# A change to a kernel

A Trainium2 kernel in raw Bass. Each change is traced through the code before it is run; then its result is given, and at the end why.

## The inputs

From the reference program:

~~~python
kernel_name = 'mk_gnn_resnorm_d1_gnn_r8_4a25e2'
_drawn_inputs = setup_inputs
def setup_inputs(seed: int=0):
    np.random.seed(seed)
    _w = jnp.asarray
    def _rec_inputs():
        import jax
        import jax.numpy as jnp
        _gk = jax.random.key(seed)
        x = -0.0005121 + 1.001 * jax.random.normal(jax.random.fold_in(_gk, 1), (12500, 64), jnp.float32)
        src = jax.random.randint(jax.random.fold_in(_gk, 2), (400000,), 0, 12500, jnp.int32)
        dst = jnp.minimum((12500 * jax.random.uniform(jax.random.fold_in(_gk, 3), (400000,)) ** 2.0).astype(jnp.int32), 99999)
        _o = jnp.argsort(dst, stable=True)
        src = src[_o]
        dst = dst[_o]
        edge_attr_64 = -8.16379e-05 + 0.999858 * jax.random.normal(jax.random.fold_in(_gk, 12), (400000, 64), jnp.float32)
        return (x, src, dst, edge_attr_64)
    x, src, dst, edge_attr_64 = _rec_inputs()
    def _L0_gnn_setup():
        import jax, jax.numpy as jnp
        import numpy as np
        N_NODES = 6250
        N_EDGES = 200000
        HID = 64
        key = jax.random.key(seed)
        ks = jax.random.split(key, 8)
        node_feat = jax.random.normal(ks[0], (N_NODES, HID), dtype=jnp.float32)
        edge_feat = jax.random.normal(ks[1], (N_EDGES, HID), dtype=jnp.float32)
        src = jax.random.randint(ks[2], (N_EDGES,), 0, N_NODES, dtype=jnp.int32)
        dst = jax.random.randint(ks[3], (N_EDGES,), 0, N_NODES, dtype=jnp.int32)
        s1 = 1.0 / np.sqrt(HID)
        s2 = 1.0 / np.sqrt(2 * HID)
        W1 = jax.random.uniform(ks[4], (HID, 2 * HID), jnp.float32, -s1, s1)
        b1 = jax.random.uniform(ks[5], (2 * HID,), jnp.float32, -s1, s1)
        W2 = jax.random.uniform(ks[6], (2 * HID, HID), jnp.float32, -s2, s2)
        b2 = jax.random.uniform(ks[7], (HID,), jnp.float32, -s2, s2)
        return {'node_feat': node_feat, 'edge_feat': edge_feat, 'src': src, 'dst': dst, 'W1': W1, 'b1': b1, 'W2': W2, 'b2': b2}
    _L0_gnn_all = _L0_gnn_setup()
    _L0_gnn_in = {k: v for k, v in _L0_gnn_all.items() if k in ('W1', 'b1', 'W2', 'b2')}
    del _L0_gnn_all
    return {'x': x, 'src': src, 'dst': dst, 'edge_attr_64': edge_attr_64, 'L0_gnn_W1': _L0_gnn_in['W1'], 'L0_gnn_b1': _L0_gnn_in['b1'], 'L0_gnn_W2': _L0_gnn_in['W2'], 'L0_gnn_b2': _L0_gnn_in['b2']}
def setup_inputs(seed=0):
    import zlib
    import numpy as np
    out = dict(_drawn_inputs(seed))
    spreads = {}
    factors = {'L0_gnn_b1': 3.143}
    for name, (base, spread) in spreads.items():
        noise = np.random.default_rng([zlib.crc32(name.encode()), seed]).standard_normal(out[name].shape)
        drawn = base * np.exp(spread * noise) if base else spread * noise
        out[name] = jnp.asarray(drawn.astype(out[name].dtype))
    for name, factor in factors.items():
        out[name] = (out[name] * factor).astype(out[name].dtype)
    return out
~~~

## The kernel

This version passes the check below. Parts that the changes do not touch are left out, as marked.

~~~python
import math
import numpy as np
from collections import namedtuple
from contextlib import ExitStack
import concourse.bass as bass
from concourse import mybir
P = 128
LN_EPS = 1e-5
PARTS = 3
TOP = 256
CROWS = 86
SLOT = 12
FINE = 16
RARE = 1e-7
Unit = namedtuple("Unit", "first width nodes block row passes")
Slot = namedtuple("Slot", "group col n width key_cols pieces")
Piece = namedtuple("Piece", "unit at cols opens closes")
def rare_above(mean, cap):
    if mean >= cap:
        return False
    term, total, k = math.exp(-mean + (cap + 1) * math.log(mean) - math.lgamma(cap + 2)), 0.0, cap + 1
    while term > 1e-30:
        total, k = total + term, k + 1
        term *= mean / k
    return total <= RARE
def plan(n_nodes, n_edges, counted, hi):
    before = lambda n: n_edges * math.sqrt(min(n, n_nodes) / n_nodes)
    spread = lambda e: math.sqrt(e * (1 - e / n_edges))
# ... lines 29 to 31 left out
    def runs(n, w):
        d, t = before(n + w) - before(n), 1
        while not rare_above(d, P * t - (FINE - 1)):
            t += 1
        return t
    units, windows, n, block, row, made = [], [], 0, 0, 0, 0
    while n < end:
        best = None
# ... lines 40 to 44 left out
        _, w, nodes, ts = best
# ... lines 46 to 61 left out
    slots, at = [], 0
# ... lines 63 to 76 left out
    groups = -(-at // P)
    ranges = []
    for g in range(groups):
        low, high = windows[g * P][0], windows[min(at, g * P + P) - 1][0]
        a = math.floor((before(low) - 5.5 * spread(before(low))) / FINE) - 1
        b = math.ceil((before(high) + 5.5 * spread(before(high))) / FINE) + 1
        ranges.append((max(0, a), min(counted // FINE, b)))
    return units, slots, windows, ranges
def narrow_chunks(n_nodes, n_edges, chunk, wide, most):
    before = lambda n: n_edges * math.sqrt(min(n, n_nodes) / n_nodes)
    count = 0
    while count < most:
        at = chunk * (count + 1)
        node = math.ceil(n_nodes * ((at + 5.5 * math.sqrt(at * (1 - at / n_edges))) / n_edges) ** 2)
        mean = before(node + wide) - before(node + 1)
        tail = mean - chunk
        if tail <= 0 or math.exp(-tail * tail / (2 * mean)) > RARE:
            break
        count += 1
    return count
def in_sixteens(rows):
    return (0, rows // 16 * 16), (rows // 16 * 16, rows)
def within(value, top):
    return value if isinstance(value, int) else value.with_bounds(min_val=0, max_val=top)
def timeline(units, slots, groups, gathered, counted):
    cost = [x.n * (67 + 51 * x.width) + 290 for x in slots]
    S, total = len(slots), sum(cost)
    FIRST, LAST = 45.0, 20.0 + 6.45 * gathered + 1.4 * groups
    begin, run = [], 0
    for c in cost:
        begin.append(FIRST + (LAST - FIRST) * run / total)
        run += c
    chunk = (LAST - 20.0) / gathered
    gathers_at = [[] for _ in range(S + 1)]
    s = 0
    for g in range(5 * gathered):
        while s < S and begin[s] < 20.0 + chunk * g / 5:
            s += 1
        gathers_at[s].append(divmod(g, 5))
    pairs = [(20.0 + chunk * (k + 2) + 5.0, "gather", k) for k in range(0, gathered - 1, 2)]
    pairs += [(42.0 + (LAST - 42.0) * (i + 1.) / counted, "count", i) for i in range(0, counted - 1, 2)]
    pairs.sort()
    jobs_at = [[] for _ in range(S + 1)]
    s = 0
    for q, (t, kind, i) in enumerate(pairs):
        while s < S and begin[s] < t:
            s += 1
        jobs_at[s] += [(2 * q, kind, i), (2 * q + 1, kind, i + 1)]
    kind, i = ("gather", gathered - 1) if gathered % 2 else ("count", counted - 1)
    jobs_at[S].append((2 * len(pairs), kind, i))
    return gathers_at, jobs_at
def build(nc, x, src, dst, edge_attr, w1, b1, w2, b2, out):
    f32, i32, i16, bf16 = mybir.dt.float32, mybir.dt.int32, mybir.dt.int16, mybir.dt.bfloat16
    f16 = mybir.dt.float16
    ALU, ACT, AX = mybir.AluOpType, mybir.ActivationFunctionType, mybir.AxisListType
    N, D = x.shape
    E = src.shape[0]
    HID = w1.shape[1]
    TILES = 5
    CHUNK = P * TILES
    NCH = E // CHUNK
    ROWS = NCH // TILES
    ROW = TILES * CHUNK
    RT = TILES * TILES
    CCH = CROWS * TILES
    GCH = NCH - CCH
    assert NCH % 2 == 1
    COUNTED = CCH * CHUNK
    assert NCH * CHUNK == E and ROWS * TILES == NCH and ROWS <= P
    SHIFT = 6
    WIN = 1 << SHIFT
    NWIN = -(-N // WIN)
    SLIM = WIN // 2
    NARROW_ROWS = narrow_chunks(N, E, CHUNK, SLIM, CCH) // TILES
    width_of = lambda kind, i: SLIM if kind == "count" and (i | 1) < NARROW_ROWS * TILES else WIN
    HI = -(-N // P)
    LOG_P = P.bit_length() - 1
    FH = 8
    FN = FH * P
    FB = N // FN
    FREST = HI - FB * FH
    LAST = N - (HI - 1) * P
    AGG = max(HI * P, N + WIN)
    assert FB % 2 == 0 and FREST == 2 and FREST * P <= 512
    FINES = ROW // FINE
    CFINE = CROWS * FINES
    UNITS, SLOTS, WINDOWS, RANGES = plan(N, E, COUNTED, HI)
    NU, NS, GROUPS = len(UNITS), len(SLOTS), len(RANGES)
    BLOCKS = UNITS[-1].block + 1
    assert UNITS[-1].first + UNITS[-1].nodes <= N and BLOCKS >= 4 and GROUPS <= P
    SPAN = max(b - a for a, b in RANGES)
    REC = 3 * FINE
    RUN = P // FINE
    PAD = max(0, max(RANGES[r // P][1] + RUN * j + RUN for r, (_, _, j) in enumerate(WINDOWS)) - CFINE)
    assert PAD <= 5 * P
    DENSE = [u for u, x in enumerate(UNITS) if max(x.passes) * P > TOP]
    single = lambda g: len({(w, j) for _, w, j in WINDOWS[g * P:g * P + P]}) == 1 and all(
        n - m == w for (m, w, _), (n, _, _) in zip(WINDOWS[g * P:g * P + P], WINDOWS[g * P + 1:g * P + P]))
    LISTED = next(g for g in range(GROUPS) if all(single(k) for k in range(g, GROUPS)))
    LIST = LISTED * P
    EVEN = [(a, b) for a in range(LISTED, GROUPS) for b in range(a + 1, GROUPS + 1)
            if all(WINDOWS[g * P][:2] == (WINDOWS[a * P][0] + (g - a) * P * WINDOWS[a * P][1], WINDOWS[a * P][1]) for g in range(a, b))
            and (a == LISTED or WINDOWS[a * P][1] != WINDOWS[a * P - 1][1]) and (b == GROUPS or WINDOWS[b * P][1] != WINDOWS[b * P - 1][1])]
    assert [g for a, b in EVEN for g in range(a, b)] == list(range(LISTED, GROUPS)) and LISTED >= 2
    BLOCK_UNITS = [[u for u, x in enumerate(UNITS) if x.block == b] for b in range(BLOCKS)]
    BLOCK_ROWS = [sum(UNITS[u].nodes for u in us) for us in BLOCK_UNITS]
    BLOCK_NODE = [UNITS[us[0]].first for us in BLOCK_UNITS]
    UNIT_END = {p.unit: s for s, x in enumerate(SLOTS) for p in x.pieces if p.closes}
    BLOCK_END = [UNIT_END[us[-1]] for us in BLOCK_UNITS]
    PIECES = [(s, k) for s, x in enumerate(SLOTS) for k in range(len(x.pieces))]
    SLOT_PIECES = [sum(len(x.pieces) for x in SLOTS[:s + 1]) for s in range(NS)]
    UNIT_PIECES = {SLOTS[s].pieces[k].unit: n + 1 for n, (s, k) in enumerate(PIECES)}
    BANKS = 3
    GROUP_FIRST = [next(s for s, x in enumerate(SLOTS) if x.group == g) for g in range(GROUPS)]
    GROUP_LAST = [max(s for s, x in enumerate(SLOTS) if x.group == g) for g in range(GROUPS)]
    GATHERS_AT, JOBS_AT = timeline(UNITS, SLOTS, GROUPS, GCH, CCH)
    PLACE = {(kind, i): place for jobs in JOBS_AT for place, kind, i in jobs}
    at_slots = lambda pairs: {s: [g for t, g in pairs if t == s] for s in {t for t, _ in pairs}}
    EARLY_GROUPS = 2
    later = range(EARLY_GROUPS, GROUPS)
    SEARCH_LOAD = at_slots([(max(0, GROUP_FIRST[g] - 18), g) for g in later])
    SEARCH = at_slots([(max(0, GROUP_FIRST[g] - 11), g) for g in later])
    SUBTRACT = at_slots([(max(0, GROUP_FIRST[g] - 6), g) for g in later])
    TURN_TABLE = at_slots([(max(0, GROUP_FIRST[g] - 5), g) for g in later])
    MULTIPLY, TURN_SUMS, ADD_SUMS = {}, {}, {}
# ... lines 202 to 211 left out
    BY_PE = GCH // 6 * 2
    assert BY_PE % 2 == 0 and BY_PE <= GCH
    XC = PARTS * D + 1
    LAG = 4
    OSLOTS = 3
    RING = 3
    TABLES = 3
    GSLOTS, XSLOTS, CSLOTS = 4, 6, 6
# ... lines 220 to 222 left out
    x_v = x[0:(HI - 1) * P, :].rearrange("(h p) f -> p h f", p=P)
    src_c = src.rearrange("(c p j) -> c p j", p=P, j=TILES)
    out_v = out[0:(HI - 1) * P, :].rearrange("(h p) f -> p h f", p=P)
    record_dram = nc.dram_tensor("edge_records", (CFINE + PAD, REC), i16, kind="Internal").ap()
    most_dram = nc.dram_tensor("fine_most", (CFINE,), i16, kind="Internal").ap()
    chunk_dram = nc.dram_tensor("chunk_rows", (2, NCH), i32, kind="Internal").ap()
    with ExitStack() as ctx:
        def sb(name, shape, dt=f32):
            return ctx.enter_context(nc.sbuf_tensor(name, shape, dt))
        def sem(name):
            return ctx.enter_context(nc.semaphore(name))
# ... lines 234 to 252 left out
        onehot = [sb(f"onehot{s}", [P, 2 * TILES * WIN]) for s in range(OSLOTS)]
        oh_lo = [sb(f"oh_lo{k}", [P, SLOT * P], bf16) for k in range(RING)]
# ... lines 255 to 259 left out
        most_b = [sb(f"most_b{k}", [P, SPAN], i16) for k in range(2)]
        less_b = sb("less_b", [P, SPAN], bf16)
        found = [sb(f"found{k}", [P, 1]) for k in range(2)]
        run_at = [sb(f"run_at{k}", [P, 1], i32) for k in range(2)]
        node_t = sb("node_t", [P, GROUPS])
        node_key = sb("node_key", [P, GROUPS])
        run_t = sb("run_t", [P, GROUPS])
        sums = sb("sums", [P, XC])
        most = sb("most", [ROWS, FINES], i16)
        least = sb("least", [ROWS, TILES])
        chunk_most = sb("chunk_most", [ROWS, TILES])
# ... lines 271 to 288 left out
        stage = x_parts[0:ROWS, 0:HI * PARTS * D].bitcast(f32)
        src_f, hi = stage[:, 0:ROW], stage[0:CROWS, ROW:2 * ROW]
        record_out = counts[0][0:CROWS, 0:FINES * REC].bitcast(f32).rearrange("t (b k) -> t b k", k=REC // 2)
        pad_out = onehot[0][:, 0:5 * REC // 2]
        node_list, run_list = (counts[1][0:1, k * LIST:(k + 1) * LIST].bitcast(i16) for k in range(2))
        assert 2 * LIST <= HI * P - 2 * D and LISTED <= ROWS
        list_i = [onehot[1][0:LISTED, k * P // 2:(k + 1) * P // 2].bitcast(i16) for k in range(2)]
        list_f = [onehot[1][0:LISTED, (k + 1) * P:(k + 2) * P] for k in range(2)]
        XH = HI // 2
# ... lines 298 to 309 left out
        counted_ps = ctx.enter_context(nc.psum_tensor("counted_ps", [P, 2048], f32))
# ... lines 311 to 315 left out
        chunk_ps = [ctx.enter_context(nc.psum_tensor(f"chunk_ps{k}", [P, 512], f32)) for k in range(2)]
        sums_ps = ctx.enter_context(nc.psum_tensor("sums_ps", [P, 512], f32))
        turn_ps = ctx.enter_context(nc.psum_tensor("turn_ps", [P, 512], f32))
        consts_made, lists_made, idents_made = sem("consts_made"), sem("lists_made"), sem("idents_made")
        evens_made = sem("evens_made")
# ... lines 321 to 323 left out
        step, most_made, rel_made, records_made, chunk_made = (sem("step"), sem("most_made"), sem("rel_made"),
                                                               sem("records_made"), sem("chunk_made"))
        src_copied, src_scaled, wide_seen = sem("src_copied"), sem("src_scaled"), sem("wide_seen")
        turned = {n: sem(f"turned_{n}") for n in ("idx", "rel")}
        taken = {n: sem(f"taken_{n}") for n in ("idx", "rel")}
        most_out, records_out, chunk_out_done, chunk_rows_in = (sem("most_out"), sem("records_out"), sem("chunk_out_done"),
                                                                sem("chunk_rows_in"))
        x_pad, x_ones = sem("x_pad"), sem("x_ones")
        parted = [[sem(f"parted{h}_{k}") for k in range(PARTS)] for h in range(2)]
        rest = [sem("rest0"), sem("rest1")]
        b2_parted, b2_rest = sem("b2_parted"), sem("b2_rest")
        agg_zeroed, degrees_zeroed, over_zeroed = sem("agg_zeroed"), sem("degrees_zeroed"), sem("over_zeroed")
        most_in = [sem("most_in0"), sem("most_in1")]
        searched, run_ready = sem("searched"), sem("run_ready")
# ... lines 338 to 359 left out
        TURNED = {"idx": (in_chunk(src_f), [count_ps[0][:, 0:512], count_ps[0][:, 512:1024]], 4),
                  "rel": (in_chunk(rel), chunk_ps, 4)}
        def turns(name):
            _, banks, per = TURNED[name]
            for g, k in enumerate(range(0, RT, per)):
                n = min(per, RT - k)
                yield k, n, banks[g % 2][:, 0:n * ROWS].rearrange("p (k t) -> p k t", k=n)
        NTURNS = {name: len(list(turns(name))) for name in TURNED}
        ADDED = {}
# ... lines 369 to 378 left out
        ALL_ADDED = len(ADDED)
# ... lines 380 to 383 left out
        LISTS = 0
        runs_of = []
# ... lines 386 to 393 left out
                    runs_of[-1] = runs_of[-1][0], runs_of[-1][1] + 1, w, t
                else:
                    runs_of.append((r, 1, w, t))
        NLISTS, EVENS = 2 * len(runs_of), len(EVEN) + 1
        CONSTS = 10
        assert sum(n * t for _, n, _, t in runs_of) == LIST
        @block.sync
        def _(sp):
# ... lines 402 to 404 left out
            def load_gathered(k):
                s = k % GSLOTS
                sp.dma_start(gmsg[:, s * TILES * D:(s + 1) * TILES * D], edge_v[CCH + k]).then_inc(gin[s], 16)
            def load_counted(i):
                s = i % CSLOTS
                sp.dma_start(cmsg[:, s * TILES * D:(s + 1) * TILES * D], edge_v[i]).then_inc(cin[s], 16)
            def load_most(g):
                a, b = RANGES[g]
                if g >= 2:
                    sp.wait_ge(searched, g - 1)
                sp.dma_start(most_b[g % 2][:, 0:b - a],
                             most_dram[a:b].rearrange("(o n) -> o n", o=1).broadcast_to([P, b - a])).then_inc(most_in[g % 2], 16)
            sp.wait_ge(consts_made, 1)
            sp.dma_start(record_dram[CFINE:CFINE + PAD, :].rearrange("(a b) k -> a (b k)", b=1),
                         pad_out[0:PAD, 0:REC // 2].bitcast(i16)).then_inc(records_out, 16)
            sp.wait_ge(most_made, 1)
            for a, b in in_sixteens(CROWS):
                sp.dma_start(most_dram[a * FINES:b * FINES].rearrange("(t k) -> t k", k=FINES), most[a:b, :]).then_inc(most_out, 16)
            sp.wait_ge(lists_made, NLISTS)
            for k, of in enumerate((node_list, run_list)):
                sp.dma_start(list_i[k], of.rearrange("o (g p) -> o g p", g=LISTED)).then_inc(lists_moved, 16)
            sp.wait_ge(most_out, 32)
            for g in range(EARLY_GROUPS):
                load_most(g)
            for k in range(2):
# ... lines 430 to 432 left out
            for a, b in in_sixteens(CROWS):
                sp.dma_start(record_dram[a * FINES:b * FINES, :].rearrange("(t b) k -> t (b k)", b=FINES),
                             counts[0][a:b, 0:FINES * REC].bitcast(i16)).then_inc(records_out, 16)
            for k in range(2, GSLOTS):
                load_gathered(k)
# ... lines 438 to 472 left out
            def load_x(b, k):
                sp.dma_start(x_res[k], x_v[:, bass.ds(within(b * FH, (FB - 1) * FH), FH), :]).then_inc(x_res_in[k], 16)
            sp.wait_ge(hid_summed, 1)
            load_x(0, 0)
            load_x(1, 1)
            def store(b, k):
                sp.wait_ge(out_ready, b + 1)
                sp.dma_start(out_v[:, bass.ds(within(b * FH, (FB - 1) * FH), FH), :], outb[k]).then_inc(stored[k], 16)
            with sp.Fori(0, FB - 2, 2) as b:
                for k in range(2):
# ... lines 483 to 495 left out
        @block.gpsimd
        def _(pool):
            nc.gpsimd.memset(pad_out, 1.0e7).then_inc(consts_made, 1)
            nc.gpsimd.memset(ident[:, :], 0.0).then_inc(idents_made, 1)
            pool.wait_ge(idents_made, 1)
            nc.gpsimd.affine_select(out=ident[:, :], in_=ident[:, :], compare_op=ALU.not_equal, fill=1.0, base=0,
                                    pattern=[[-1, P]], channel_multiplier=1).then_inc(idents_made, 1)
            def iota(to, pattern, base, done, by_row=0):
                nc.gpsimd.iota(to, pattern=pattern, base=base, channel_multiplier=by_row,
                               allow_small_or_imprecise_dtypes=True).then_inc(done, 1)
            nc.gpsimd.memset(zeros_b[:, :], 0.0).then_inc(consts_made, 1)
            nc.gpsimd.memset(below_half[:, :], -(P - 1) / (2.0 * P)).then_inc(consts_made, 1)
            iota(iota_row[:, :], [[1, WIN]], 0, consts_made)
            iota(iota_key[:, :], [[1, 4 * HI]], 1, consts_made)
            iota(iota_lo[:, :], [[1, P]], 0, consts_made)
            nc.gpsimd.memset(ones_b[:, :], 1.0).then_inc(consts_made, 1)
            nc.gpsimd.memset(eps[:, :], LN_EPS).then_inc(consts_made, 1)
            nc.gpsimd.memset(less_top[:, :], -float(TOP)).then_inc(consts_made, 1)
            nc.gpsimd.memset(zero[:, :], 0.0).then_inc(consts_made, 1)
            for r, n, w, t in runs_of:
                iota(node_list[:, r:r + n * t], [[w, n], [0, t]], WINDOWS[r][0], lists_made)
                iota(run_list[:, r:r + n * t], [[0, n], [RUN, t]], 0, lists_made)
            for a, b in EVEN:
                iota(node_t[:, a:b], [[P * WINDOWS[a * P][1], b - a]], WINDOWS[a * P][0], evens_made, WINDOWS[a * P][1])
            nc.gpsimd.memset(run_t[:, LISTED:], 0.0).then_inc(evens_made, 1)
            nc.gpsimd.memset(ones_f[:, :], 1.0).then_inc(signs_made, 1)
            nc.gpsimd.memset(signs[:, :], 0.0).then_inc(signs_made, 1)
            nc.gpsimd.memset(degrees[:, :], 0.0).then_inc(degrees_zeroed, 1)
            nc.gpsimd.memset(over[:, len(DENSE):], 0.0).then_inc(over_zeroed, 1)
            nc.gpsimd.memset(x_all[:, (HI - 1) * D:], 0.0).then_inc(x_pad, 1)
            def gather(k, j):
                t = k % XSLOTS
                if k >= XSLOTS and j == 0:
                    if k - XSLOTS < BY_PE:
                        pool.wait_ge(summed, PLACE["gather", k - XSLOTS] + 1)
                    else:
                        pool.wait_ge(mixed, (k - XSLOTS - BY_PE) // 2 + 1)
                at, of = t * TILES + j, k * TILES + j
                pool.indirect_dma_start(xmsg[:, at * D:(at + 1) * D], None, x,
                                        bass.IndirectOffsetOnAxis(ap=idx_t[:, of:of + 1], axis=0)
                                        ).then_inc(gathered[t], 16)
            def load_records(g):
                pool.wait_ge(run_ready, g + 1)
                pool.wait_ge(records_out, 48)
                if g >= 2:
                    pool.wait_ge(tables_turned, g - 1)
                pool.indirect_dma_start(records[g % 2][:, :], None, record_dram,
                                        bass.IndirectOffsetOnAxis(ap=run_at[g % 2][:, 0:1], axis=0)
                                        ).then_inc(records_in[g % 2], 16)
# ... lines 545 to 555 left out
            with pool.If(0 < redo):
                nc.gpsimd.iota(win_start, pattern=[[WIN, NWIN]], base=0, channel_multiplier=0,
                               allow_small_or_imprecise_dtypes=True).then_inc(redo_iota, 1)
                with pool.Fori(32, 32 * NCH + 1, 32) as due:
                    pool.wait_ge(consts_made, CONSTS)
                    pool.wait_ge(redo_in, due)
                    for j in range(TILES):
                        pool.indirect_dma_start(gmsg[:, j * D:(j + 1) * D], None, x,
                                                bass.IndirectOffsetOnAxis(ap=idx_redo[:, j:j + 1], axis=0),
                                                compute_op=ALU.add).then_inc(redo_gathered, 16)
            def normalize(b, k, n=FH, first=False):
                pool.wait_ge(rstd_ready, b + 1)
                if not first:
                    pool.wait_ge(stored[k], b * 8 - 8 * k)
                nc.gpsimd.tensor_tensor(outb[k][:, 0:n, :], cen[k][:, 0:n, :],
                                        rstd[k][:, 0:n].unsqueeze(2).broadcast_to([P, n, D]),
                                        ALU.mult).then_inc(out_ready, 1)
            normalize(0, 0, first=True)
            normalize(1, 1, first=True)
# ... lines 575 to 579 left out
        def _(act):
            act.wait_ge(consts_made, CONSTS)
            nc.scalar.copy(lists[:, 3 * ROW:], zeros_b[:, 0:1].broadcast_to([P, AGG - 3 * ROW])).then_inc(agg_zeroed, 1)
            act.wait_ge(src_in, 32)
            nc.scalar.activation(hi, src_i[0:CROWS, :], ACT.Identity, bias=below_half[0:CROWS, 0:1],
                                 scale=1.0 / P).then_inc(src_scaled, 1)
            nc.scalar.copy(src_f, src_i).then_inc(src_copied, 1)
            def part(h, k):
                if k == 0:
                    act.wait_ge(x_in, 32)
                else:
                    act.wait_ge(rest[h], k)
                nc.scalar.copy(x_part(h, k),
                               x_half[h].rearrange("p (h f) -> p h f", h=XH)).then_inc(parted[h][k], 1)
# ... lines 594 to 602 left out
            act.wait_ge(src_copied, 1)
            nc.scalar.copy(lists[:, 0:2 * ROW], zeros_b[:, 0:1].broadcast_to([P, 2 * ROW])).then_inc(agg_zeroed, 1)
            def copy_tables(g):
                act.wait_ge(tables_turned, g + 1)
                if g >= TABLES:
                    act.wait_ge(slot_made, GROUP_LAST[g - TABLES] + 1)
                nc.scalar.activation(tables[g % TABLES][:, :, :], turn_ps[:, 0:2 * P].unsqueeze(2).broadcast_to([P, 2 * P, 2]),
                                     ACT.Relu, bias=zero[:, 0:1]).then_inc(tables_copied, 1)
# ... lines 611 to 617 left out
            def keep_unit(u):
                unit = UNITS[u]
                act.wait_ge(piece_used, UNIT_PIECES[u])
                if u == BLOCK_UNITS[unit.block][0]:
                    if unit.block == 0:
                        act.wait_ge(records_out, 48)
                    elif unit.block == 1:
                        for h in range(2):
# ... lines 626 to 636 left out
            def copy_sums(b):
                n = BLOCK_ROWS[b]
                act.wait_ge(block_summed, b + 1)
                if b >= 1:
                    act.wait_ge(sums_turned, b)
                else:
                    act.wait_ge(degrees_zeroed, 1)
                nc.scalar.copy(degrees[0:n, b:b + 1], sums_ps[0:n, XC - 1:XC])
                nc.scalar.copy(sums[0:n, 0:XC - 1], sums_ps[0:n, 0:XC - 1]).then_inc(sums_copied, 1)
# ... lines 646 to 660 left out
            act.wait_ge(weights_in, 80)
            def relu(b, k, n=FH, first=False):
                act.wait_ge(hid_summed, b + 1)
                if not first:
                    act.wait_ge(y_summed, b - 1)
                nc.scalar.activation(hid[k][:, 0:n * P], count_ps[k][:, 0:n * P], ACT.Relu,
                                     bias=b1_sb[:, 0:1]).then_inc(hid_ready, 1)
            def square(b, k, n=FH):
                act.wait_ge(cen_ready, b + 1)
                nc.scalar.activation(sq[k][:, 0:n, :], cen[k][:, 0:n, :], ACT.Square).then_inc(sq_ready, 1)
            def root(b, k, n=FH):
                act.wait_ge(var_ready, b + 1)
                nc.scalar.activation(std[k][:, 0:n], var[k][:, 0:n], ACT.Sqrt, bias=eps[:, 0:1],
                                     scale=1.0 / D).then_inc(std_ready, 1)
# ... lines 675 to 689 left out
        def _(dve):
            chain = [0]
            def link(ins):
                chain[0] += 1
                ins.then_inc(step, 1)
                dve.wait_ge(step, chain[0])
            fine = lambda a: a.rearrange("t (b e) -> t b e", e=FINE)
            dve.wait_ge(idents_made, 2)
# ... lines 698 to 702 left out
            dve.wait_ge(dst_in, 32)
            nc.vector.tensor_reduce(most[:, :], fine(dst_i), axis=AX.X, op=ALU.max).then_inc(most_made, 1)
            dve.wait_ge(src_scaled, 1)
            link(nc.vector.tensor_scalar(hi, hi, float(3 << 22), float(3 << 22), ALU.add, ALU.subtract))
            nc.vector.scalar_tensor_tensor(out=record_out[:, :, FINE:FINE + FINE // 2].bitcast(f16), in0=fine(hi), scalar=-float(P),
                                           in1=fine(src_i[0:CROWS, :]), op0=ALU.mult, op1=ALU.add).then_inc(records_made, 1)
            dve.wait_ge(lists_moved, 32)
            for k in range(2):
                nc.vector.tensor_copy(list_f[k], list_i[k]).then_inc(list_read, 1)
            nc.vector.scalar_tensor_tensor(out=record_out[:, :, 0:FINE], in0=fine(dst_i[0:CROWS, :]), scalar=float(HI),
                                           in1=fine(hi), op0=ALU.mult, op1=ALU.add).then_inc(records_made, 1)
            dve.wait_ge(list_turned, 1)
            dve.wait_ge(evens_made, EVENS)
            nc.vector.tensor_copy(node_t[:, 0:LISTED], turn_ps[:, 0:LISTED]).then_inc(list_kept, 1)
            nc.vector.tensor_copy(run_t[:, 0:LISTED], turn_ps[:, P:P + LISTED]).then_inc(list_kept, 1)
            dve.wait_ge(list_kept, 2)
            nc.vector.tensor_scalar(node_key[:, :], node_t[:, :], float(HI), -1.0, ALU.mult, ALU.add).then_inc(list_kept, 1)
            dve.wait_ge(list_kept, 3)
            def search(g):
                a, b = RANGES[g]
                dve.wait_ge(most_in[g % 2], 16 * (g // 2 + 1))
                nc.vector.tensor_scalar(less_b[:, 0:b - a], most_b[g % 2][:, 0:b - a], node_t[:, g:g + 1], 0.0, ALU.is_lt,
                                        ALU.add, accum_out=found[g % 2][:, 0:1]).then_inc(searched, 1)
                dve.wait_ge(searched, g + 1)
                if g >= 2:
                    dve.wait_ge(records_in[g % 2], 16 * (g // 2))
                nc.vector.scalar_tensor_tensor(out=run_at[g % 2][:, :], in0=found[g % 2][:, :], scalar=float(a),
                                               in1=run_t[:, g:g + 1], op0=ALU.add, op1=ALU.add).then_inc(run_ready, 1)
            def subtract(g):
                dve.wait_ge(records_in[g % 2], 16 * (g // 2 + 1))
                if g >= 2:
                    dve.wait_ge(tables_turned, g - 1)
                low = records[g % 2][:, :].bitcast(f16).rearrange("p (b k) -> p b k", k=REC)[:, :, 2 * FINE:REC]
                nc.vector.tensor_copy(lows[g % 2][:, :].rearrange("p (b e) -> p b e", e=FINE), low).then_inc(keys_ready, 1)
                of = records[g % 2][:, :].bitcast(f32).rearrange("p (b k) -> p b k", k=REC // 2)[:, :, 0:FINE]
                nc.vector.tensor_scalar(keys[g % 2][:, :].rearrange("p (b e) -> p b e", e=FINE), of, node_key[:, g:g + 1],
                                        float(8 * HI), ALU.subtract, ALU.min).then_inc(keys_ready, 1)
            for g in range(EARLY_GROUPS):
                search(g)
            link(nc.vector.tensor_reduce(least[:, :], dst_i.rearrange("t (s e) -> t s e", s=TILES), axis=AX.X, op=ALU.min))
            nc.vector.tensor_tensor(rel.rearrange("t (s e) -> t s e", s=TILES), dst_i.rearrange("t (s e) -> t s e", s=TILES),
# ... lines 744 to 748 left out
            link(nc.vector.tensor_tensor(span_i[:, :], chunk_most[:, :], least[:, :], ALU.subtract))
            nc.vector.tensor_scalar(chunk_out[:, 0, :], span_i[:, :], SHIFT, None, ALU.arith_shift_right).then_inc(chunk_made, 1)
            nc.vector.tensor_copy(chunk_out[:, 1, :], least[:, :]).then_inc(chunk_made, 1)
            dve.wait_ge(over_zeroed, 1)
# ... lines 753 to 763 left out
            def mix(pair):
                i, n = pair[0][2], len(pair)
                s, t = i % GSLOTS, i % XSLOTS
                for _, _, k in pair:
                    dve.wait_ge(gin[k % GSLOTS], 16 * (k // GSLOTS + 1))
                    dve.wait_ge(gathered[k % XSLOTS], 16 * TILES * (k // XSLOTS + 1))
                to = gmsg[:, s * TILES * D:(s + n) * TILES * D]
                nc.vector.tensor_tensor(to, to, xmsg[:, t * TILES * D:(t + n) * TILES * D], ALU.add).then_inc(mixed, 1)
            def mark(pair):
                (place, kind, i), n = pair[0], len(pair) * TILES
                c, w = i if kind == "count" else CCH + i, width_of(kind, i)
                if place >= 2 * OSLOTS:
                    dve.wait_ge(summed, place - 2 * OSLOTS + 2)
                nc.vector.tensor_tensor(
                    onehot[place // 2 % OSLOTS][:, 0:n * w].rearrange("p (j n) -> p j n", j=n),
                    node_ps[:, 0:w].unsqueeze(1).broadcast_to([P, n, w]),
                    rel_t[:, c * TILES:c * TILES + n].unsqueeze(2).broadcast_to([P, n, w]),
                    ALU.is_equal).then_inc(marked, 1)
            JOB = {place: (kind, i) for jobs in JOBS_AT for place, kind, i in jobs}
            at_regs = {kind: [dve.alloc_register(f"at_{kind}{k}") for k in range(TILES)] for kind in ("gather", "count")}
            def add(place):
                kind, i = JOB[place]
                if i % TILES == 0:
# ... lines 787 to 789 left out
                before = ADDED_BEFORE["chunk", place]
                dve.wait_ge(summed, min(place | 1, NCH - 1) + 1)
                if before:
                    dve.wait_ge(added, before)
                w = width_of(kind, i)
                to = halves[place % 2][:, bass.ds(at, w)]
                nc.vector.tensor_tensor(to, to, chunk_ps[place // 2 % 2][place % 2 * D:(place % 2 + 1) * D, 0:w],
                                        ALU.add).then_inc(added, 1)
            def add_sums(b):
                n, first = BLOCK_ROWS[b], BLOCK_NODE[b]
                dve.wait_ge(sums_turned, b + 1)
                if ADDED_BEFORE["block", b]:
                    dve.wait_ge(added, ADDED_BEFORE["block", b])
                to = halves[0][:, first:first + n]
                nc.vector.tensor_tensor(to, to, turn_ps[0:D, 256:256 + n], ALU.add).then_inc(added, 1)
            def make_slot(s):
                slot = SLOTS[s]
# ... lines 807 to 820 left out
            def take_part(h, k):
                dve.wait_ge(parted[h][k], 1)
                left = x_half[h].rearrange("p (h f) -> p h f", h=XH)
                nc.vector.tensor_tensor(left, left, x_part(h, k), ALU.subtract).then_inc(rest[h], 1)
# ... lines 825 to 850 left out
            dve.wait_ge(unit_kept, NU)
            dve.wait_ge(unit_checked, len(DENSE))
            dve.wait_ge(wide_seen, 1)
            dve.wait_ge(sums_copied, BLOCKS)
            dve.wait_ge(signs_made, 2)
            nc.vector.tensor_reduce(signs[:, 0:1], degrees[:, :], axis=AX.X, op=ALU.add).then_inc(signs_made, 1)
            nc.vector.tensor_reduce(signs[:, 1:2], over[:, :], axis=AX.X, op=ALU.max).then_inc(signs_made, 1)
            nc.vector.tensor_reduce(signs[0:ROWS, 2:3], chunk_out[:, 0, :], axis=AX.X, op=ALU.max).then_inc(signs_made, 1)
            dve.wait_ge(signs_summed, 1)
            nc.vector.tensor_scalar(signs_row[:, 0:1], sums_ps[0:1, 256:257], float(COUNTED), None,
                                    ALU.not_equal).then_inc(redo_step, 1)
            nc.vector.tensor_reduce(signs_row[:, 1:2], sums_ps[0:1, 257:259], axis=AX.X, op=ALU.add).then_inc(redo_step, 1)
            dve.wait_ge(redo_step, 2)
            nc.vector.tensor_tensor(signs_row[:, 2:3], signs_row[:, 0:1], signs_row[:, 1:2], ALU.add).then_inc(redo_step, 1)
            dve.wait_ge(redo_step, 3)
            nc.vector.tensor_scalar(redo_i[:, :], signs_row[:, 2:3], 1.0, None, ALU.min).then_inc(redo_known, 1)
            dve.wait_ge(redo_known, 1)
            redo = dve.value_load(redo_i[0:1, 0:1], min_val=0, max_val=1)
            more = dve.alloc_register("extra_windows")
            extra_regs, least_regs = [dve.alloc_register("extra")], [dve.alloc_register("least")]
            with dve.If(0 < redo):
# ... lines 872 to 877 left out
                with dve.Fori(0, NCH) as c:
# ... lines 879 to 882 left out
                    with dve.Fori(0, extra + 1) as w:
                        due = dve.snap(more, min_val=1, max_val=NCH * NWIN)
                        nc.vector.scalar_tensor_tensor(
# ... lines 886 to 888 left out
                            in1=rel_t[:, bass.ds(c * TILES, TILES)].unsqueeze(2).broadcast_to([P, TILES, WIN]),
                            op0=ALU.add, op1=ALU.is_equal).then_inc(redo_marked, 1)
                        dve.wait_ge(redo_summed, due)
                        to = halves[0][:, bass.ds((first_at + w * WIN).with_bounds(min_val=0, max_val=N - 1), WIN)]
# ... lines 893 to 896 left out
            def center(b, k, n=FH):
                dve.wait_ge(y_summed, b + 1)
                dve.wait_ge(x_res_in[k], b * 8 + (16 - 8 * k) if n == FH else b * 8 + 32)
                y = chunk_ps[k][:, 0:n * D].rearrange("p (h f) -> p h f", h=n)
                nc.vector.tensor_tensor(res[k][:, 0:n, :], y, x_res[k][:, 0:n, :], ALU.add).then_inc(res_ready, 1)
                dve.wait_ge(res_ready, b + 1)
                nc.vector.tensor_reduce(tot[k][:, 0:n], res[k][:, 0:n, :], axis=AX.X, op=ALU.add).then_inc(tot_ready, 1)
                dve.wait_ge(tot_ready, b + 1)
                nc.vector.scalar_tensor_tensor(
                    out=cen[k][:, 0:n, :], in0=tot[k][:, 0:n].unsqueeze(2).broadcast_to([P, n, D]),
                    scalar=-1.0 / D, in1=res[k][:, 0:n, :], op0=ALU.mult, op1=ALU.add).then_inc(cen_ready, 1)
            def variance(b, k, n=FH):
                dve.wait_ge(sq_ready, b + 1)
                nc.vector.tensor_reduce(var[k][:, 0:n], sq[k][:, 0:n, :], axis=AX.X, op=ALU.add).then_inc(var_ready, 1)
            def invert(b, k, n=FH):
                dve.wait_ge(std_ready, b + 1)
                nc.vector.reciprocal(rstd[k][:, 0:n], std[k][:, 0:n]).then_inc(rstd_ready, 1)
            def recenter(b, k, n=FH):
                dve.wait_ge(out_ready, b - 1)
                center(b, k, n)
# ... lines 917 to 933 left out
            def turn(name):
                flat, _, _ = TURNED[name]
                for g, (k, n, ps) in enumerate(turns(name)):
                    if g >= 2:
                        pe.wait_ge(taken[name], g - 1)
                    for i in range(n):
                        s, j = divmod(k + i, TILES)
                        tr = nc.tensor.transpose(ps[:, i, :], flat[0:ROWS, s, j, :], ident[0:ROWS, 0:ROWS])
                    tr.then_inc(turned[name], 1)
# ... lines 943 to 951 left out
            def turn_table(g, added_sums=0):
                pe.wait_ge(keys_ready, 2 * g + 2)
                pe.wait_ge(idents_made, 3)
                if g:
                    pe.wait_ge(tables_copied, g)
                if added_sums:
                    pe.wait_ge(added, added_sums)
                nc.tensor.transpose(turn_ps[:, 0:P], keys[g % 2][:, :], ident[:, :])
                nc.tensor.matmul(turn_ps[:, P:2 * P], lows[g % 2][:, :], ident_h[:, :], start=True, stop=True).then_inc(tables_turned, 1)
# ... lines 961 to 964 left out
            def rows_of(place, kind, i):
                if kind == "count":
                    s = i % CSLOTS
                    pe.wait_ge(cin[s], 16 * (i // CSLOTS + 1))
                    return [cmsg[:, s * TILES * D:(s + 1) * TILES * D]]
                s, t = i % GSLOTS, i % XSLOTS
                if i >= BY_PE:
                    pe.wait_ge(mixed, (i - BY_PE) // 2 + 1)
                    return [gmsg[:, s * TILES * D:(s + 1) * TILES * D]]
                pe.wait_ge(gin[s], 16 * (i // GSLOTS + 1))
                pe.wait_ge(gathered[t], 16 * TILES * (i // XSLOTS + 1))
                return [gmsg[:, s * TILES * D:(s + 1) * TILES * D], xmsg[:, t * TILES * D:(t + 1) * TILES * D]]
# ... lines 977 to 1021 left out
            def turn_sums(b, tables_due):
                n = BLOCK_ROWS[b]
                pe.wait_ge(sums_copied, b + 1)
                pe.wait_ge(tables_copied, tables_due)
                if b:
                    pe.wait_ge(added, ADDED["block", b - 1])
                for k in range(PARTS):
                    mm = nc.tensor.matmul(turn_ps[0:D, 256:256 + n], sums[0:n, k * D:(k + 1) * D], ident[0:n, 0:n],
                                          start=(k == 0), stop=(k == PARTS - 1))
                mm.then_inc(sums_turned, 1)
# ... lines 1032 to 1078 left out
            def hidden(b, k, n=FH, first=False):
                if not first:
                    pe.wait_ge(hid_ready, b - 1)
                for o in range(0, n * P, 512):
                    m = min(512, n * P - o)
                    mm = nc.tensor.matmul(count_ps[k][:, o:o + m], w1_sb[:, :], lists[:, bass.ds(within(b * FN + o, AGG - m), m)],
                                          start=True, stop=True)
                mm.then_inc(hid_summed, 1)
            def project(b, k, n=FH, first=False):
                pe.wait_ge(hid_ready, b + 1)
                if not first:
                    pe.wait_ge(res_ready, b - 1)
                for part in range(PARTS):
                    nc.tensor.matmul(chunk_ps[k][:, 0:n * D], ones_b[0:1, :],
                                     b2_parts[:, part:part + 1, :].broadcast_to([1, n, D]), start=(part == 0), stop=False,
                                     skip_group_check=True)
                for i in range(n):
                    mm = nc.tensor.matmul(chunk_ps[k][:, i * D:(i + 1) * D], hid[k][:, i * P:(i + 1) * P], w2_sb[:, :],
                                          start=False, stop=(i == n - 1), skip_group_check=True)
                mm.then_inc(y_summed, 1)
# ... lines 1099 to 1112 left out
INPUTS = ["x", "src", "dst", "edge_attr_64", "L0_gnn_W1", "L0_gnn_b1", "L0_gnn_W2", "L0_gnn_b2"]
def kernel(**inputs):
# ... lines 1115 to 1118 left out
    for name in INPUTS:
        a = np.ascontiguousarray(inputs[name])
        arrays[f"in_{name}"] = a
        args.append(nc.dram_tensor(f"in_{name}", a.shape, mybir.dt.from_np(a.dtype), kind="ExternalInput").ap())
    shape = inputs["x"].shape
    args.append(nc.dram_tensor("out_nodes", shape, mybir.dt.float32, kind="ExternalOutput").ap())
# ... lines 1125 to 1128 left out
~~~

## The check

Each version is built for the chip and then run in the instruction-level simulator with its race detector on. The run must end, and the outputs must be finite and agree with the reference within bounds. A version can fail by a data race, a semaphore race, a deadlock, NaN or inf, wrong values, a read of memory that it has not written, or a refusal by the build. The simulator fills memory that was never written with NaN and refuses most reads of bytes that still belong to an earlier tile.

## Change 1, to the kernel above

~~~diff
--- before.py
+++ after.py
@@ -10,11 +10,12 @@
 TOP = 256
 CROWS = 86
 SLOT = 12
-FINE = 16
+FINE = 4
 RARE = 1e-7
 Unit = namedtuple("Unit", "first width nodes block row passes")
 Slot = namedtuple("Slot", "group col n width key_cols pieces")
 Piece = namedtuple("Piece", "unit at cols opens closes")
+Range = namedtuple("Range", "first step length")
 def rare_above(mean, cap):
     if mean >= cap:
         return False
@@ -77,10 +78,16 @@
     groups = -(-at // P)
     ranges = []
     for g in range(groups):
-        low, high = windows[g * P][0], windows[min(at, g * P + P) - 1][0]
-        a = math.floor((before(low) - 5.5 * spread(before(low))) / FINE) - 1
-        b = math.ceil((before(high) + 5.5 * spread(before(high))) / FINE) + 1
-        ranges.append((max(0, a), min(counted // FINE, b)))
+        starts = [before(b) for b, _, _ in windows[g * P:g * P + P]]
+        low = [math.floor((e - 5.5 * spread(e)) / FINE) - 1 for e in starts]
+        high = [math.ceil((e + 5.5 * spread(e)) / FINE) + 1 for e in starts]
+        best = None
+        for step in range(counted // FINE // P):
+            first = min(a - p * step for p, a in enumerate(low))
+            length = max(a - p * step for p, a in enumerate(high)) - first
+            if best is None or length < best.length:
+                best = Range(first, step, length)
+        ranges.append(best)
     return units, slots, windows, ranges
 def narrow_chunks(n_nodes, n_edges, chunk, wide, most):
     before = lambda n: n_edges * math.sqrt(min(n, n_nodes) / n_nodes)
@@ -164,11 +171,16 @@
     NU, NS, GROUPS = len(UNITS), len(SLOTS), len(RANGES)
     BLOCKS = UNITS[-1].block + 1
     assert UNITS[-1].first + UNITS[-1].nodes <= N and BLOCKS >= 4 and GROUPS <= P
-    SPAN = max(b - a for a, b in RANGES)
+    SPAN = max(x.length for x in RANGES)
+    in_rows = lambda n: -(-max(1, n) // 16) * 16
+    FRONT = in_rows(-min(x.first for x in RANGES))
+    BACK = in_rows(max(x.first + (P - 1) * x.step + x.length for x in RANGES) - CFINE)
     REC = 3 * FINE
     RUN = P // FINE
-    PAD = max(0, max(RANGES[r // P][1] + RUN * j + RUN for r, (_, _, j) in enumerate(WINDOWS)) - CFINE)
-    assert PAD <= 5 * P
+    nth = [j for _, _, j in WINDOWS] + [WINDOWS[-1][2]] * (GROUPS * P - len(WINDOWS))
+    PAD = max(RANGES[r // P].first + r % P * RANGES[r // P].step + RANGES[r // P].length + RUN * (j + 1) for r, j in enumerate(nth))
+    PAD = -(-(PAD - CFINE) // P)
+    assert 0 < PAD <= RUN and max(FRONT, BACK) <= 160 * P
     DENSE = [u for u, x in enumerate(UNITS) if max(x.passes) * P > TOP]
     single = lambda g: len({(w, j) for _, w, j in WINDOWS[g * P:g * P + P]}) == 1 and all(
         n - m == w for (m, w, _), (n, _, _) in zip(WINDOWS[g * P:g * P + P], WINDOWS[g * P + 1:g * P + P]))
@@ -223,8 +235,8 @@
     x_v = x[0:(HI - 1) * P, :].rearrange("(h p) f -> p h f", p=P)
     src_c = src.rearrange("(c p j) -> c p j", p=P, j=TILES)
     out_v = out[0:(HI - 1) * P, :].rearrange("(h p) f -> p h f", p=P)
-    record_dram = nc.dram_tensor("edge_records", (CFINE + PAD, REC), i16, kind="Internal").ap()
-    most_dram = nc.dram_tensor("fine_most", (CFINE,), i16, kind="Internal").ap()
+    record_dram = nc.dram_tensor("edge_records", (CFINE + PAD * P, REC), i16, kind="Internal").ap()
+    most_dram = nc.dram_tensor("fine_most", (FRONT + CFINE + BACK,), i16, kind="Internal").ap()
     chunk_dram = nc.dram_tensor("chunk_rows", (2, NCH), i32, kind="Internal").ap()
     with ExitStack() as ctx:
         def sb(name, shape, dt=f32):
@@ -264,6 +276,8 @@
         node_t = sb("node_t", [P, GROUPS])
         node_key = sb("node_key", [P, GROUPS])
         run_t = sb("run_t", [P, GROUPS])
+        row_at = sb("row_at", [P, 1])
+        begins = [sb(f"begins{k}", [P, 1]) for k in range(2)]
         sums = sb("sums", [P, XC])
         most = sb("most", [ROWS, FINES], i16)
         least = sb("least", [ROWS, TILES])
@@ -289,7 +303,8 @@
         stage = x_parts[0:ROWS, 0:HI * PARTS * D].bitcast(f32)
         src_f, hi = stage[:, 0:ROW], stage[0:CROWS, ROW:2 * ROW]
         record_out = counts[0][0:CROWS, 0:FINES * REC].bitcast(f32).rearrange("t (b k) -> t b k", k=REC // 2)
-        pad_out = onehot[0][:, 0:5 * REC // 2]
+        pad_out = onehot[0][:, 0:PAD * REC // 2]
+        front_out, back_out = (oh_lo[1 + k][0:16, 0:n // 16].bitcast(i16) for k, n in enumerate((FRONT, BACK)))
         node_list, run_list = (counts[1][0:1, k * LIST:(k + 1) * LIST].bitcast(i16) for k in range(2))
         assert 2 * LIST <= HI * P - 2 * D and LISTED <= ROWS
         list_i = [onehot[1][0:LISTED, k * P // 2:(k + 1) * P // 2].bitcast(i16) for k in range(2)]
@@ -328,6 +343,7 @@
         taken = {n: sem(f"taken_{n}") for n in ("idx", "rel")}
         most_out, records_out, chunk_out_done, chunk_rows_in = (sem("most_out"), sem("records_out"), sem("chunk_out_done"),
                                                                 sem("chunk_rows_in"))
+        ends_made, slanted = sem("ends_made"), sem("slanted")
         x_pad, x_ones = sem("x_pad"), sem("x_ones")
         parted = [[sem(f"parted{h}_{k}") for k in range(PARTS)] for h in range(2)]
         rest = [sem("rest0"), sem("rest1")]
@@ -394,7 +410,7 @@
                     runs_of[-1] = runs_of[-1][0], runs_of[-1][1] + 1, w, t
                 else:
                     runs_of.append((r, 1, w, t))
-        NLISTS, EVENS = 2 * len(runs_of), len(EVEN) + 1
+        NLISTS, EVENS = 2 * len(runs_of), len(EVEN) + 2
         CONSTS = 10
         assert sum(n * t for _, n, _, t in runs_of) == LIST
         @block.sync
@@ -409,21 +425,23 @@
                 s = i % CSLOTS
                 sp.dma_start(cmsg[:, s * TILES * D:(s + 1) * TILES * D], edge_v[i]).then_inc(cin[s], 16)
             def load_most(g):
-                a, b = RANGES[g]
+                x = RANGES[g]
                 if g >= 2:
                     sp.wait_ge(searched, g - 1)
-                sp.dma_start(most_b[g % 2][:, 0:b - a],
-                             most_dram[a:b].rearrange("(o n) -> o n", o=1).broadcast_to([P, b - a])).then_inc(most_in[g % 2], 16)
+                sp.dma_start(most_b[g % 2][:, 0:x.length],
+                             bass.AP(most_dram.tensor, FRONT + x.first, [[x.step, P], [1, x.length]])).then_inc(most_in[g % 2], 16)
             sp.wait_ge(consts_made, 1)
-            sp.dma_start(record_dram[CFINE:CFINE + PAD, :].rearrange("(a b) k -> a (b k)", b=1),
-                         pad_out[0:PAD, 0:REC // 2].bitcast(i16)).then_inc(records_out, 16)
+            sp.dma_start(record_dram[CFINE:, :].rearrange("(a b) k -> a (b k)", a=P), pad_out.bitcast(i16)).then_inc(records_out, 16)
+            sp.wait_ge(ends_made, 2)
+            sp.dma_start(most_dram[0:FRONT].rearrange("(o n) -> o n", o=16), front_out).then_inc(most_out, 16)
+            sp.dma_start(most_dram[FRONT + CFINE:].rearrange("(o n) -> o n", o=16), back_out).then_inc(most_out, 16)
             sp.wait_ge(most_made, 1)
             for a, b in in_sixteens(CROWS):
-                sp.dma_start(most_dram[a * FINES:b * FINES].rearrange("(t k) -> t k", k=FINES), most[a:b, :]).then_inc(most_out, 16)
+                sp.dma_start(most_dram[FRONT + a * FINES:FRONT + b * FINES].rearrange("(t k) -> t k", k=FINES), most[a:b, :]).then_inc(most_out, 16)
             sp.wait_ge(lists_made, NLISTS)
             for k, of in enumerate((node_list, run_list)):
                 sp.dma_start(list_i[k], of.rearrange("o (g p) -> o g p", g=LISTED)).then_inc(lists_moved, 16)
-            sp.wait_ge(most_out, 32)
+            sp.wait_ge(most_out, 64)
             for g in range(EARLY_GROUPS):
                 load_most(g)
             for k in range(2):
@@ -496,6 +514,8 @@
         @block.gpsimd
         def _(pool):
             nc.gpsimd.memset(pad_out, 1.0e7).then_inc(consts_made, 1)
+            nc.gpsimd.memset(front_out, -1).then_inc(ends_made, 1)
+            nc.gpsimd.memset(back_out, 32767).then_inc(ends_made, 1)
             nc.gpsimd.memset(ident[:, :], 0.0).then_inc(idents_made, 1)
             pool.wait_ge(idents_made, 1)
             nc.gpsimd.affine_select(out=ident[:, :], in_=ident[:, :], compare_op=ALU.not_equal, fill=1.0, base=0,
@@ -518,6 +538,7 @@
             for a, b in EVEN:
                 iota(node_t[:, a:b], [[P * WINDOWS[a * P][1], b - a]], WINDOWS[a * P][0], evens_made, WINDOWS[a * P][1])
             nc.gpsimd.memset(run_t[:, LISTED:], 0.0).then_inc(evens_made, 1)
+            iota(row_at[:, :], [[0, 1]], 0, evens_made, 1)
             nc.gpsimd.memset(ones_f[:, :], 1.0).then_inc(signs_made, 1)
             nc.gpsimd.memset(signs[:, :], 0.0).then_inc(signs_made, 1)
             nc.gpsimd.memset(degrees[:, :], 0.0).then_inc(degrees_zeroed, 1)
@@ -719,15 +740,18 @@
             nc.vector.tensor_scalar(node_key[:, :], node_t[:, :], float(HI), -1.0, ALU.mult, ALU.add).then_inc(list_kept, 1)
             dve.wait_ge(list_kept, 3)
             def search(g):
-                a, b = RANGES[g]
+                x = RANGES[g]
                 dve.wait_ge(most_in[g % 2], 16 * (g // 2 + 1))
-                nc.vector.tensor_scalar(less_b[:, 0:b - a], most_b[g % 2][:, 0:b - a], node_t[:, g:g + 1], 0.0, ALU.is_lt,
+                nc.vector.tensor_scalar(less_b[:, 0:x.length], most_b[g % 2][:, 0:x.length], node_t[:, g:g + 1], 0.0, ALU.is_lt,
                                         ALU.add, accum_out=found[g % 2][:, 0:1]).then_inc(searched, 1)
+                nc.vector.scalar_tensor_tensor(out=begins[g % 2][:, :], in0=row_at[:, :], scalar=float(x.step),
+                                               in1=run_t[:, g:g + 1], op0=ALU.mult, op1=ALU.add).then_inc(slanted, 1)
                 dve.wait_ge(searched, g + 1)
+                dve.wait_ge(slanted, g + 1)
                 if g >= 2:
                     dve.wait_ge(records_in[g % 2], 16 * (g // 2))
-                nc.vector.scalar_tensor_tensor(out=run_at[g % 2][:, :], in0=found[g % 2][:, :], scalar=float(a),
-                                               in1=run_t[:, g:g + 1], op0=ALU.add, op1=ALU.add).then_inc(run_ready, 1)
+                nc.vector.scalar_tensor_tensor(out=run_at[g % 2][:, :], in0=found[g % 2][:, :], scalar=float(x.first),
+                                               in1=begins[g % 2][:, :], op0=ALU.add, op1=ALU.add).then_inc(run_ready, 1)
             def subtract(g):
                 dve.wait_ge(records_in[g % 2], 16 * (g // 2 + 1))
                 if g >= 2:
@@ -737,6 +761,7 @@
                 of = records[g % 2][:, :].bitcast(f32).rearrange("p (b k) -> p b k", k=REC // 2)[:, :, 0:FINE]
                 nc.vector.tensor_scalar(keys[g % 2][:, :].rearrange("p (b e) -> p b e", e=FINE), of, node_key[:, g:g + 1],
                                         float(8 * HI), ALU.subtract, ALU.min).then_inc(keys_ready, 1)
+            dve.wait_ge(lists_made, NLISTS + 1)
             for g in range(EARLY_GROUPS):
                 search(g)
             link(nc.vector.tensor_reduce(least[:, :], dst_i.rearrange("t (s e) -> t s e", s=TILES), axis=AX.X, op=ALU.min))
~~~

### Trace

1. The hunks, in order.
- `FINE` goes 16 to 4, and a namedtuple `Range` is added.
- `plan` returns `Range(first, step, length)`, a slanted window per partition.
- `SPAN`, `FRONT`, `BACK` and `PAD` are recomputed; `REC`, `RUN` and `FINES` follow `FINE`.
- `record_dram` has `PAD * P` extra rows; `most_dram` has front and back ends.
- New buffers are `row_at` and `begins[2]`; `pad_out` is resized; `front_out` and `back_out` are views of `oh_lo[1]` and `oh_lo[2]`.
- New semaphores are `ends_made` and `slanted`; `EVENS` becomes `len(EVEN) + 2`.
- Sync queue: slanted `load_most`, two DMAs for the ends, and `most_out` waited at 64.
- Pool: two memsets on `ends_made`, and an iota of `row_at` on `evens_made`.
- Vector: `search` uses `begins`; one new wait on `lists_made` stands before the early searches.

2. Sizes. E = 400000, `CHUNK` = 640, `NCH` = 625, `ROWS` = 125, `ROW` = 3200. `FINES` goes 200 to 800 and `CFINE` is 86*800 = 68800. `REC` goes 48 to 12 and `RUN` goes 8 to 32. A row of records holds 800*12 = 9600 int16, equal to 200*48 before. A gathered run holds 32*12 = 384 int16, equal to 8*48. `record_out[:, :, FINE:FINE + FINE // 2]` is columns 4 to 5 of 6 float32 words, bitcast to 4 halves. Subtract's low slice is `2 * FINE:REC`, 8 to 11, also 4 halves. The layouts agree.

3. Does the pad DMA match in shape? `record_dram[CFINE:, :]` has `PAD*128` rows; with a = 128 each row is `PAD*12` int16. `pad_out` is `PAD*12//2` float32 columns, bitcast to `PAD*12` int16. With `PAD <= RUN` = 32 that is at most 192 float32 columns of `onehot[0]`, whose width is 2*5*64 = 640. It fits. Its memset increments `consts_made` first on Pool and the DMA waits for `consts_made` 1. `records_out` gets 16 for the pad and 32 for the two record stores, so the waits for 48 remain exact.

4. The ends. `front_out` takes `n // 16` columns of a bf16 buffer 1536 wide, on 16 partitions; the assert bounds n by 20480, so at most 1280 columns. The int16 fills -1 and 32767 are representable. Sync waits for `ends_made` 2 after both memsets, then issues the two DMAs. `most_out` receives 16 four times: front, back, rows 0 to 79, rows 80 to 85. The wait for 64 is the total, so all four stores have landed, by the Trainium skill's DMA page, before `load_most(0)` reads DRAM.

5. May a slot overwrite `oh_lo[1]` while the front DMA reads it? `make_slot` is partly left out. Its keys come from `records_in`, which needs `run_ready`, which needs `most_in`, and that load is issued after `most_out` 64. The printed chain orders it for consumers of the searched records.

6. Bounds of the slanted read. The lowest element is `FRONT + x.first`, for partition 0, and `FRONT >= -min(first)`. The highest end is `first + 127*step + length`, covered by `BACK`. Each destination row is `x.length`, at most `SPAN`. The pattern `[[x.step, P], [1, x.length]]` is on the DRAM side; overlapping source rows are legal, since a source may repeat.

7. Is the start index right? For partition p, `found` counts entries below the node within a window starting at `first + p*step`. `begins` = `p*step + run_t`, and `run_at` = `found + first + begins`. That is the absolute record row. These values are below about 73000, exact in float32. The -1 entries ahead count as less, so a negative start cancels.

8. Ordering in `search`. `begins` is written with `slanted` +1 and read after `slanted >= g + 1`. One increment per search makes the count exact. The next writer of the same buffer is search g+2, behind search g+1's waits on `searched` and `slanted`. `found` is covered by `searched >= g + 1`.

9. `row_at`. Its iota increments `evens_made`. Increments are `len(EVEN)` iotas, the `run_t` memset and `row_at`, in total `len(EVEN) + 2` = `EVENS`. Vector does `dve.wait_ge(evens_made, EVENS)` before `list_kept`, hence before `search(0)`. So `row_at` is already ordered, without any further wait.

10. What then satisfies `dve.wait_ge(lists_made, NLISTS + 1)`? Incrementers of `lists_made` are the two iotas in `for r, n, w, t in runs_of:`, one on `node_list` and one on `run_list`. With R runs that is 2R. `NLISTS` is `2 * len(runs_of)` = 2R. First trip leaves 2, a middle trip k leaves 2k, the last leaves 2R. The wait wants 2R + 1.

11. Could an added instruction give the extra one? The added Pool instructions go to `ends_made` twice and `evens_made` once. No added line names `lists_made` as an increment. The loop on Pool is static and runs once. The existing user `sp.wait_ge(lists_made, NLISTS)` treats 2R as the full count. No printed line gives more; left-out regions are not assumed to.

12. Consequence. Vector has passed `list_kept` 3 and stands at 2R against 2R + 1. `search(0)` is never issued, so `searched` and `run_ready` stay 0. Pool's `load_records(0)` waits for `run_ready` 1 for ever. `rel` is never written, so the turns of "rel" and every mark also starve. The block cannot end. No schedule avoids this, since the value never rises.

13. Remaining places. `most` on SBUF grows from 200 to 800 int16 per partition, 1200 bytes; `SPAN` sizes `most_b` and `less_b`, and its total cannot be formed with the allocations left out. Operand types in the new instructions are float32 or int16 in SBUF with [P, 1] shapes, legal for Vector and Pool.

14. Weighing. The widths, pads, DMA counts and index arithmetic close. The wait on `lists_made` exceeds every printed increment by one and is met on every schedule, before the first search. The forecast is a hang, with Vector stuck at that wait.

Verdict before the run: it deadlocks (chance of passing: 4 in 100).

### Result

The version deadlocked.

~~~text
DeadlockException: Deadlock detected!
simulate(): machine quiescent with 47 timeline(s) still parked — deadlock:
  core 0 I-1595: parked on SemWait { wait: SyncWait { sync_type: semaphore, id: 148, ant_name: Some("run_ready"), wait_mode: sem_ge_imm, wait_value: Some(1), wait_reg: None }, receive_overhead_ns: 8 }
  core 0 I-18823: parked on SemWait { wait: SyncWait { sync_type: semaphore, id: 114, ant_name: Some("rel_made"), wait_mode: sem_ge_imm, wait_value: Some(1), wait_reg: None }, receive_overhead_ns: 29 }
~~~

## Trying a fix

Steps 10 to 12 found it: `lists_made` stops at `NLISTS`, so Vector never passes the wait for `NLISTS + 1`. The parked waits for `run_ready` 1 and `rel_made` 1 need its later instructions. The repair drops that wait; `evens_made` already orders `row_at`.

~~~diff
--- before.py
+++ after.py
@@ -762,5 +762,4 @@
                 nc.vector.tensor_scalar(keys[g % 2][:, :].rearrange("p (b e) -> p b e", e=FINE), of, node_key[:, g:g + 1],
                                         float(8 * HI), ALU.subtract, ALU.min).then_inc(keys_ready, 1)
-            dve.wait_ge(lists_made, NLISTS + 1)
             for g in range(EARLY_GROUPS):
                 search(g)
~~~

Without the wait Vector goes from `list_kept` 3 into `search(0)`, so `run_ready` and `rel_made` can rise. `row_at` is covered by `evens_made` at `EVENS`, and the lists by `lists_moved` 32, which follows `lists_made`. The main risk is a second fault behind the hang: the left-out reuse of `oh_lo[1]` and `oh_lo[2]`, or the slanted windows reaching stored values. The printed counts and bounds agree, so a pass is likely. Chance of passing: 90 in 100.

The patched version passed the check.

The run confirms that the printed counts carry the kernel to the end once the wait is gone; the patched version was not run on a chip. The patch cures the fault and gives up nothing that the slanted search needs. The cause places the increment of `rel_made` after the early searches; that increment is in left-out lines, so this part is a likely reading. No other printed place shows the same slip.

## Why change 1 failed

The deciding rule comes from the code: a wait must not exceed the sum of its semaphore's increments. Before the change the printed wait, `sp.wait_ge(lists_made, NLISTS)`, asked for exactly that sum. A chip would hang too (not run); the Trainium skill's page on debugging hangs names unsatisfiable semaphore waits as a usual cause.

The trace in hindsight. The forecast was right. Step 10 decided it by setting 2R increments against a wait for 2R + 1, and step 11 showed that the added Pool instructions signal other semaphores. Step 12 named `run_ready` at 1 and the unwritten `rel`, which fit the two waits in the message. Steps 10 to 12 hold.

Step 13 is false in a detail that does not touch the verdict: `front_out` and `back_out` are views of 16 partitions by `n // 16` columns, not [P, 1], and `run_at`, the output of a changed instruction in `search`, is int32.

Step 5 leaned on `make_slot`, which is partly left out. Step 11 leaned on no left-out line raising `lists_made`; the result agrees with that. Step 13 left the SBUF total open; the failing version was built and reached the simulator, so space was no obstacle. The patched version keeps the slanted windows, the end pads and `begins`, and it passed, so what steps 3 to 9 closed did not fail its check.

To carry over. When a change adds a semaphore wait with a computed threshold, sum every increment of that semaphore over its static loops and compare the total with the threshold. Check also whether the new operand is signalled on that semaphore at all: here `row_at` counts on `evens_made`, not `lists_made`.
